# A change to a kernel

A Trainium2 kernel in raw Bass for eight cores. Each change is traced through the code before it is run; then its result is given, and at the end why.

## The inputs

From the reference program:

~~~python
kernel_name = 'mk_seq_preln_d1_jaxref_1024_db268a'
def setup_inputs(seed: int = 0):
    np.random.seed(seed)
    _w = jnp.asarray
    def _L0_attn_setup():
        import jax, jax.numpy as jnp
        import numpy as np
        NUM_HEADS = 1
        LN_EPS = 1e-05
        key = jax.random.key(seed)
        ks = jax.random.split(key, 4)
        B, L, D = (8, 4096, 1024)
        x = jax.random.normal(ks[0], (B, L, D), dtype=jnp.float32)
        qkv_w = jax.random.normal(ks[1], (3 * D, D), dtype=jnp.float32) * np.float32(np.sqrt(1.0 / D))
        qkv_b = jnp.zeros((3 * D,), dtype=jnp.float32)
        proj_w = jax.random.normal(ks[2], (D, D), dtype=jnp.float32) * np.float32(np.sqrt(1.0 / D))
        proj_b = jnp.zeros((D,), dtype=jnp.float32)
        return {'x': x, 'norm_w': jnp.ones((D,), dtype=jnp.float32), 'norm_b': jnp.zeros((D,), dtype=jnp.float32), 'qkv_w': qkv_w, 'qkv_b': qkv_b, 'proj_w': proj_w, 'proj_b': proj_b}
    _L0_attn_in = _L0_attn_setup()
    def _L0_ffn_setup():
        import jax, jax.numpy as jnp
        import numpy as np
        MANT_BITS = 8
        _PWL_X = jnp.linspace(-4.0, 4.0, 33, dtype=jnp.float32)
        _PWL_Y = 0.5 * _PWL_X * (1.0 + jax.lax.erf(_PWL_X / jnp.sqrt(jnp.float32(2.0))))
        def float2fix(x, mantissa_bits):
            s = jnp.float32(2.0 ** mantissa_bits)
            q = jnp.round(x * s) / s
            return x + jax.lax.stop_gradient(q - x)
        def pwlin_gelu_basic(x, mantissa_bits_in, mantissa_bits_out):
            xq = float2fix(x, mantissa_bits_in)
            y = jnp.interp(xq, _PWL_X, _PWL_Y)
            y = jnp.where(xq > 4.0, xq, jnp.where(xq < -4.0, jnp.float32(0.0), y))
            return float2fix(y, mantissa_bits_out)
        key = jax.random.key(seed)
        k_x, k_w1, k_b1, k_w2, k_b2 = jax.random.split(key, 5)
        dim, ff_dim = (1024, 4096)
        B, S = (32, 512)
        sc1 = 1.0 / np.sqrt(dim)
        sc2 = 1.0 / np.sqrt(ff_dim)
        return {'x': jax.random.normal(k_x, (B, S, dim), dtype=jnp.float32), 'w1': jax.random.uniform(k_w1, (dim, ff_dim), jnp.float32, -sc1, sc1), 'b1': jax.random.uniform(k_b1, (ff_dim,), jnp.float32, -sc1, sc1), 'w2': jax.random.uniform(k_w2, (ff_dim, dim), jnp.float32, -sc2, sc2), 'b2': jax.random.uniform(k_b2, (dim,), jnp.float32, -sc2, sc2)}
    _L0_ffn_in = _L0_ffn_setup()
    _d = {
        "L0_attn_x": _L0_attn_in["x"],
        "L0_attn_norm_w": _L0_attn_in["norm_w"],
        "L0_attn_norm_b": _L0_attn_in["norm_b"],
        "L0_attn_qkv_w": _L0_attn_in["qkv_w"],
        "L0_attn_qkv_b": _L0_attn_in["qkv_b"],
        "L0_attn_proj_w": _L0_attn_in["proj_w"],
        "L0_attn_proj_b": _L0_attn_in["proj_b"],
        "L0_ffn_w1": _L0_ffn_in["w1"],
        "L0_ffn_b1": _L0_ffn_in["b1"],
        "L0_ffn_w2": _L0_ffn_in["w2"],
        "L0_ffn_b2": _L0_ffn_in["b2"],
    }
    _x0 = _d["L0_attn_x"]
    _d["L0_attn_x"] = jax.random.normal(jax.random.fold_in(jax.random.key(seed), 1), (16, 2048, 1024), dtype=_x0.dtype)
    del _x0
    return _d
~~~

## The kernel

This version passes the check below. Parts that the changes do not touch are left out, as marked.

~~~python
import contextlib
import numpy as np
import ml_dtypes
import concourse.bass as bass
import concourse.mybir as mybir
from concourse.bass_utils import run_bass_kernel_spmd
F32 = mybir.dt.float32
BF16 = mybir.dt.bfloat16
I32 = mybir.dt.int32
AF = mybir.ActivationFunctionType
ALU = mybir.AluOpType
AX = mybir.AxisListType
T = 4096
TB = 2048
NB = 16
D = 1024
FF = 4096
NF = 32
LAG = 4
SCALE = float(np.float32(1.0) / np.float32(np.sqrt(np.float32(2048.0))))
EPS = 1e-5
BASE = 1152
CAP = 229344
OFF_Z = BASE
OFF_WQ = OFF_Z + 32768
OFF_WK = OFF_WQ + 16384
OFF_P = OFF_WK + 16384
OFF_GW = OFF_P + 16384
OFF_WV = OFF_GW + 16384
OFF_TM = OFF_WV + 16384
OFF_ZT = OFF_TM + 16384
OFF_N = OFF_ZT + 32768
OFF_EZ = OFF_N + 16384
OFF_RING = OFF_EZ + 4096
OFF_RB = OFF_RING + 6 * 4096
OFF_NW = OFF_RB + 4096
OFF_ROWS = OFF_NW + 4096
OFF_BVR = OFF_ROWS + 4096
OFF_SMALL = OFF_BVR + 2048
DTB = {F32: 4, BF16: 2, I32: 4}
LO = [0, 1, 2, 3]
HI = [4, 5, 6, 7]
XB = [LO, HI]
YB = [HI, LO]
G_GROUPS = [(0, 512, 1024, 0, 0), (1, 640, 1024, 1, 0), (7, 896, 1024, 1, 384), (2, 768, 1024, 2, 0),
            (6, 768, 1024, 2, 256), (3, 896, 1024, 3, 0), (5, 640, 1024, 3, 128), (3, 384, 896, 4, 0),
            (2, 256, 768, 5, 0), (4, 512, 1024, 6, 0), (1, 128, 640, 7, 0), (0, 0, 512, 8, 0)]
G_BANK = [[0, 1, 2, 3, 7, 6, 0, 5, 4], [3, 4, 5, 6, 7, 0, 1, 2, 3]]
TR_PLACE = {7: (1, 0), 6: (2, 0), 5: (3, 0), 4: (0, 0), 3: (0, 512), 2: (3, 640), 1: (2, 768)}
def build_program():
    nc = bass.Bass("TRN2", target_bir_lowering=False, dynamic_dma_scratch_size=1024)
    def din(name, shape, dtype=F32):
        return nc.dram_tensor(name, shape, dtype, kind="ExternalInput").ap()
# ... lines 54 to 69 left out
    ys = nc.dram_tensor("ys", [T, D], F32, kind="ExternalOutput").ap()
    zscr = nc.dram_tensor("zscr", [T, D], BF16, kind="Internal").ap()
    z2scr = nc.dram_tensor("z2scr", [T, D], BF16, kind="Internal").ap()
    x1scr = nc.dram_tensor("x1scr", [T, D], F32, kind="Internal").ap()
    with contextlib.ExitStack() as stack:
        E = stack.enter_context
        def sb(name, shape, dtype, off):
            need = DTB[dtype]
            for s_ in shape[1:]:
                need *= s_
            assert off + need <= CAP, (name, off, need)
            return nc.alloc_sbuf_tensor_at(name, list(shape), dtype, offset=off)
        Z = sb("Z", [128, 16, 1024], BF16, OFF_Z)
# ... lines 83 to 102 left out
        b2b = sb("b2b", [128, 1024], F32, OFF_RB)
# ... lines 104 to 106 left out
        bvr = sb("bvr", [128, 8, 128], BF16, OFF_BVR)
        w1 = sb("w1", [128, 32, 1024], BF16, OFF_Z)
        w2 = sb("w2", [128, 32, 1024], BF16, OFF_P)
        yt = sb("yt", [128, 32, 512], BF16, OFF_ZT)
        z2cm = [sb("z2cmA", [128, 8, 512], BF16, OFF_NW), sb("z2cmB", [128, 8, 512], BF16, OFF_RING)]
        ub = [sb(f"ub{i}", [128, 512], I32, OFF_RING + 8192 + 2048 * i) for i in range(2)]
        xh = [sb(f"xh{i}", [128, 512], F32, OFF_RING + 12288 + 2048 * i) for i in range(6)]
        kb = [sb(f"kb{i}", [128, 512], I32, OFF_N + 10240 * i) for i in range(2)]
        mb_ = [sb(f"mb{i}", [128, 512], F32, OFF_N + 10240 * i) for i in range(2)]
        ab = [sb(f"ab{i}", [128, 512], I32, OFF_N + 10240 * i + 2048) for i in range(2)]
        rb_ = [sb(f"rbits{i}", [128, 512], I32, OFF_N + 10240 * i + 4096) for i in range(2)]
        ga = [sb(f"ga{i}", [128, 512], F32, OFF_N + 10240 * i + 6144) for i in range(2)]
        gb = [sb(f"gb{i}", [128, 512], F32, OFF_N + 10240 * i + 8192) for i in range(2)]
        small_next = [OFF_SMALL]
        def small(name, shape, dtype=F32):
            need = DTB[dtype]
            for s_ in shape[1:]:
                need *= s_
            off = small_next[0]
            small_next[0] = off + (need + 31) // 32 * 32
            return sb(name, shape, dtype, off)
# ... lines 128 to 130 left out
        b1x = small("b1x", [128, 32])
# ... lines 132 to 156 left out
        c025 = small("c025", [128, 1])
        ones = small("ones", [128, 1])
        pf = E(nc.psum_tensor("pf", [128, 4096], F32))
        def bank(i, n=512, off=0):
            return pf[:, 512 * i + off:512 * i + off + n]
        def bank16(i):
            return pf[:, 512 * i:512 * (i + 1)].bitcast(BF16)
        names = ["d_const", "d_nwb", "d_nbb", "d_rows", "d_pb", "d_b2", "d_zst", "d_zt",
                 "pe_g", "pe_tr", "pe_t1", "pe_sum", "pe_mv", "pe_s", "pe_m", "pe_n", "pe_rb", "pe_out",
                 "pe_h", "pe_o",
                 "v_set", "v_bn", "v_st", "v_sr", "v_nms", "v_ap", "v_a12", "v_g", "v_t1", "v_sc", "v_col", "v_rows",
                 "v_max", "v_mb", "v_bv", "v_bvs", "v_bvr", "v_rc", "v_w", "v_m", "v_n", "v_rb",
                 "v_x1", "v_bn2", "v_st2", "v_sr2", "v_nms2", "v_ar", "v_mul", "v_h", "v_u", "v_o",
                 "a_sd", "a_z", "a_wq", "a_sdx", "a_tr", "a_t1", "a_exp", "a_m", "a_n", "a_tl", "a_sd2",
                 "a_z2", "a_k", "a_g", "a_i",
                 "g_acc", "g_wk", "g_p", "g_wv", "g_rb", "g_w1", "g_w2", "g_d", "g_b2"]
        S = {n: E(nc.semaphore(n)) for n in names}
        d_ring = [E(nc.semaphore(f"d_ring{i}")) for i in range(6)]
        d_x1st = [E(nc.semaphore(f"d_x1st{i}")) for i in range(4)]
        d_z2st = [E(nc.semaphore(f"d_z2st{i}")) for i in range(2)]
        d_z2cm = [E(nc.semaphore(f"d_z2cm{i}")) for i in range(2)]
        d_xh = [E(nc.semaphore(f"d_xh{i}")) for i in range(6)]
        d_out = [E(nc.semaphore(f"d_out{i}")) for i in range(6)]
        U_X0, U_WQ, U_WK, U_P, U_WV, U_X1 = 0, 16, 24, 32, 40, 48
        U_O = [64, 128]
        U_W1, U_W2A, U_W2B = 80, 112, 144
        def landed(eng, u):
            eng.wait_ge(d_ring[u % 6], 16 * (u // 6 + 1))
        def sync_program(s):
            def load(u, src):
                s.dma_start(out=ring[u % 6][:], in_=src).then_inc(d_ring[u % 6], 16)
            def store_z(t):
                s.dma_start(out=zscr[128 * t:128 * (t + 1), :], in_=Z[:, t % 16, :]).then_inc(S["d_zst"], 16)
            def load_zt(b):
                for j in range(8):
                    s.dma_start(out=zt[:, j, :], in_=zscr[TB * b:TB * (b + 1), 128 * j:128 * (j + 1)],
                                transpose=True).then_inc(S["d_zt"], 16)
            def load_z2cm(c):
                for j in range(8):
                    s.dma_start(out=z2cm[c % 2][:, j, :],
                                in_=z2scr[512 * c:512 * (c + 1), 128 * j:128 * (j + 1)],
                                transpose=True).then_inc(d_z2cm[c % 2], 16)
            def x_tile(g):
                return xs[128 * g:128 * (g + 1), :]
# ... lines 201 to 291 left out
            s.wait_ge(S["g_rb"], 32)
            s.dma_start(out=b2b[:], in_=b2b_h).then_inc(S["d_b2"], 16)
            for k in range(10):
                s.wait_ge(S["g_w2"], 16 + k + 1)
# ... lines 296 to 299 left out
            for i in range(2):
                s.wait_ge(d_z2st[i], 256)
            def half_tile(ap, c, k):
                r = 128 * (4 * c + k % 4)
                return ap[r:r + 128, 512 * (k // 4):512 * (k // 4 + 1)]
            for c in range(8):
                if c < 7:
                    if c >= 1:
                        s.wait_ge(S["pe_h"], 32 * c)
                    load_z2cm(c + 1)
                for k in range(6):
                    n = 8 * c + k
                    if n >= 6:
                        s.wait_ge(d_out[n % 6], 16 * (n // 6))
                    s.dma_start(out=xh[n % 6][:], in_=half_tile(x1scr, c, k)).then_inc(d_xh[n % 6], 16)
                for k in range(8):
                    n = 8 * c + k
                    s.wait_ge(S["v_o"], n + 1)
                    s.dma_start(out=half_tile(ys, c, k), in_=xh[n % 6][:]).then_inc(d_out[n % 6], 16)
                    if k in (2, 3):
                        n2 = 8 * c + k + 4
                        s.wait_ge(d_out[n2 % 6], 16 * (n2 // 6))
                        s.dma_start(out=xh[n2 % 6][:], in_=half_tile(x1scr, c, k + 4)).then_inc(d_xh[n2 % 6], 16)
            for i in range(6):
                s.wait_ge(d_out[i], 16 * len(range(i, 64, 6)))
        def tensor_program(t):
            def g_mm(b, idx, tile, start, stop):
                row, c0, c1, gb_, off = G_GROUPS[idx]
                first = off == 0
                return t.matmul(bank(G_BANK[b][gb_], c1 - c0, off), Z[:, tile, 128 * row:128 * (row + 1)],
                                Z[:, tile, c0:c1], start=start, stop=stop, skip_group_check=not first)
            def transposes(b, j):
                if j == 7 or b == 1:
                    t.wait_ge(S["d_const"], 48)
                bk, off = TR_PLACE[j]
                out = bank16(bk)
                for i in range(j):
                    mm = t.transpose(out[:, off + 128 * i:off + 128 * (i + 1)], gm[:, i, 128 * j:128 * (j + 1)],
                                     ident[:])
                mm.then_inc(S["pe_tr"], 1)
            def col_sums(b, bk):
                t.wait_ge(S["g_acc"], 15 * (b + 1))
                for j in range(8):
                    mm = t.matmul(bank(bk, 1, j), acc[:, 128 * j:128 * (j + 1)], ones[:], start=True, stop=True)
                mm.then_inc(S["pe_sum"], 1)
            def t1_tile(b, i):
# ... lines 346 to 348 left out
                if i >= 4:
                    q = i - 4
                    t.wait_ge(S["v_t1"] if q % 2 else S["a_t1"], 8 * b + q // 2 + 1)
                for j in range(8):
                    if b == 0 and h == 0 and d == 7:
# ... lines 354 to 388 left out
            def wait_m(b, i):
                t.wait_ge(S["v_m"] if i % 2 else S["a_m"], 8 * b + i // 2 + 1)
# ... lines 391 to 409 left out
            def wait_n_slot(b, s):
                if s in (8, 9):
                    t.wait_ge(S["v_rb"], 2 * b + s - 7)
                else:
                    j = s if s < 8 else s - 2
                    t.wait_ge(S["v_n"] if j % 2 else S["a_n"], 8 * b + j // 2 + 1)
# ... lines 416 to 447 left out
            def out_tile(b, m):
                g = 16 * b + m
                pair = YB[b][2 * (m % 2)]
                if m >= 2:
                    t.wait_ge(S["v_x1"], g - 1)
                for d in range(8):
                    for h in range(2):
                        mm = t.matmul(bank(pair + h), zt[:, d, 128 * m:128 * (m + 1)],
                                      nn[:, d, 512 * h:512 * (h + 1)], start=(d == 0), stop=(d == 7))
                mm.then_inc(S["pe_out"], 1)
            def wait_n_all(b):
                t.wait_ge(S["a_n"], 8 * (b + 1))
                t.wait_ge(S["v_n"], 8 * (b + 1))
                t.wait_ge(S["d_zt"], 128 * (b + 1))
# ... lines 462 to 527 left out
            for i in range(16):
                t1_tile(1, i)
            t.wait_ge(S["v_x1"], 16)
            matvecs(1)
            scores(1)
# ... lines 533 to 536 left out
            for m in range(16):
                out_tile(1, m)
            def w1_col(ft, j):
                o = 512 * (j % 2) + 128 * (ft % 4)
                return slice(o, o + 128)
            def ffn2(c, ft, tt, h, bk):
                return t.matmul(bank(bk), yt[:, ft, 128 * tt:128 * (tt + 1)], w2[:, ft, 512 * h:512 * (h + 1)],
                                start=(ft == 0), stop=(ft == 31))
            def ffn2_first(c, ft):
                t.wait_ge(S["a_i"], 32 * c + ft + 1)
                if c == 0:
                    t.wait_ge(S["g_w2"], ft + 1)
                for tt in range(4):
                    if ft == 0 and c >= 1:
                        t.wait_ge(S["v_u"], 8 * (c - 1) + 4 + tt + 1)
                    elif ft == 0 and tt == 0:
                        t.wait_ge(S["v_x1"], 32)
                    mm = ffn2(c, ft, tt, 0, XB[c % 2][tt])
                    if ft == 31:
                        mm.then_inc(S["pe_o"], 1)
            for c in range(8):
                hb = YB[c % 2]
                if c == 0:
                    t.wait_ge(S["g_w1"], 32)
                t.wait_ge(d_z2cm[c % 2], 128 * (c // 2 + 1))
                for ft in range(32):
                    n = 32 * c + ft
                    if ft >= 4:
                        t.wait_ge(S["a_k"], n - 3)
                    elif c >= 1:
                        t.wait_ge(S["v_u"], 8 * (c - 1) + ft + 1)
                    for j in range(8):
                        mm = t.matmul(bank(hb[ft % 4]), w1[:, 4 * (ft // 4) + j // 2, w1_col(ft, j)],
                                      z2cm[c % 2][:, j, :], start=(j == 0), stop=(j == 7))
                    mm.then_inc(S["pe_h"], 1)
                    if ft >= LAG:
                        ffn2_first(c, ft - LAG)
                t.wait_ge(S["a_k"], 32 * c + 29)
                for ft in range(32 - LAG):
                    ffn2(c, ft, 0, 1, hb[0])
                for ft in range(32 - LAG, 32):
                    ffn2_first(c, ft)
                for ft in range(32 - LAG, 32):
                    mm = ffn2(c, ft, 0, 1, hb[0])
                mm.then_inc(S["pe_o"], 1)
                t.wait_ge(S["a_k"], 32 * c + 32)
                for tt in range(1, 4):
                    for ft in range(32):
                        mm = ffn2(c, ft, tt, 1, hb[tt])
                    mm.then_inc(S["pe_o"], 1)
        def vector_program(v):
            v.memset(ceps[:], EPS)
            v.memset(ceps2[:], EPS * EPS)
            v.memset(c025[:], 0.25)
            v.memset(ones[:], 1.0).then_inc(S["v_set"], 1)
            def stats(g, u):
                landed(v, u)
                if g >= 2:
                    v.wait_ge(S["v_st"], g - 1)
                for h in range(2):
                    v.bn_stats(out=bn[g % 2][:, h, :], in_=ring[u % 6][:, 512 * h:512 * (h + 1)]
                               ).then_inc(S["v_bn"], 1)
                v.wait_ge(S["v_bn"], 2 * g + 2)
                v.bn_aggr(out=mv[:, g, :], in_=bn[g % 2][:]).then_inc(S["v_st"], 1)
            def finish_stats(g):
                v.wait_ge(S["a_sd"], g + 1)
                v.reciprocal(out=sr[:, g:g + 1], in_=sd[:, g:g + 1]).then_inc(S["v_sr"], 1)
                v.wait_ge(S["v_sr"], g + 1)
                v.scalar_tensor_tensor(out=nms[:, g:g + 1], in0=mv[:, g, 0:1], scalar=-1.0, in1=sr[:, g:g + 1],
                                       op0=ALU.mult, op1=ALU.mult).then_inc(S["v_nms"], 1)
            def residual_scales(b):
                o = slice(16 * b, 16 * (b + 1))
                v.wait_ge(S["a_sdx"], b + 1)
                v.reciprocal(out=sx[:, o], in_=sdx[:, o]).then_inc(S["v_ap"], 1)
                v.wait_ge(S["v_ap"], b + 1)
                v.tensor_scalar(out=A1[:, o], in0=sx[:, o], scalar1=1.0, scalar2=None, op0=ALU.add)
                v.scalar_tensor_tensor(out=A2[:, o], in0=mv[:, o, 0], scalar=-1.0, in1=sx[:, o],
                                       op0=ALU.mult, op1=ALU.mult).then_inc(S["v_a12"], 1)
            def gram_evict(b):
                if b == 0:
# ... lines 617 to 627 left out
            def t1_evict(b, i):
                h, d = i // 8, 7 - i % 8
                v.wait_ge(S["pe_t1"], 16 * b + i + 1)
                v.tensor_copy(out=t1m[:, d, 512 * h:512 * (h + 1)],
                              in_=bank(YB[b][3 - i % 4])).then_inc(S["v_t1"], 1)
# ... lines 633 to 675 left out
            def bias_v(j):
                u = U_WV + j
                landed(v, u)
                if j == 0:
                    v.wait_ge(S["d_nbb"], 16)
                v.scalar_tensor_tensor(out=junk[:], in0=ring[u % 6][:], scalar=1.0, in1=nbb[:], op0=ALU.mult,
                                       op1=ALU.mult, accum_out=bvn[:, j:j + 1]).then_inc(S["v_bv"], 1)
            def bias_v_rows():
                v.wait_ge(S["v_bv"], 8)
                v.tensor_tensor(out=bvs[:], in0=bvn[:], in1=bvc, op=ALU.add).then_inc(S["v_bvs"], 1)
                v.wait_ge(S["v_bvs"], 1)
                for j in range(8):
                    v.tensor_scalar(out=bvr[:, j, :], in0=ident[:], scalar1=0.0, scalar2=bvs[:, j:j + 1],
                                    op0=ALU.mult, op1=ALU.add).then_inc(S["v_bvr"], 1)
            def m_evict(b, i):
                v.wait_ge(S["pe_m"], 16 * b + i + 1)
                v.tensor_copy(out=mm_[:, i // 2, 512 * (i % 2):512 * (i % 2 + 1)],
                              in_=bank((XB[b] + YB[b])[i % 8])).then_inc(S["v_m"], 1)
            def n_evict(b, i):
                s = i if i < 8 else i + 2
                v.wait_ge(S["pe_n"], 16 * b + i + 1)
                v.tensor_scalar(out=nn[:, i // 2, 512 * (i % 2):512 * (i % 2 + 1)],
                                in0=bank((XB[b] + YB[b])[s % 8]), scalar1=nwc[:, i // 2:i // 2 + 1],
                                scalar2=None, op0=ALU.mult).then_inc(S["v_n"], 1)
            def rb_evict(b):
                v.wait_ge(S["d_pb"], 16 * (b + 1))
                for h in range(2):
                    v.wait_ge(S["pe_rb"], 2 * b + h + 1)
                    v.tensor_tensor(out=rbb[:, 512 * h:512 * (h + 1)], in0=bank(XB[b][h]),
                                    in1=rbb[:, 512 * h:512 * (h + 1)], op=ALU.add).then_inc(S["v_rb"], 1)
            def x1_tile(b, m):
                g = 16 * b + m
                pair = YB[b][2 * (m % 2)]
                v.wait_ge(S["pe_out"], g + 1)
                v.wait_ge(S["g_rb"], g + 1)
                v.tensor_tensor(out=xo[g % 4][:], in0=pf[:, 512 * pair:512 * pair + 1024], in1=xo[g % 4][:],
                                op=ALU.add).then_inc(S["v_x1"], 1)
            def x1_scale(g):
                v.wait_ge(S["a_sd2"], g + 1)
                v.reciprocal(out=sr2[:, g:g + 1], in_=sd2[:, g:g + 1]).then_inc(S["v_sr2"], 1)
                v.wait_ge(S["v_sr2"], g + 1)
                v.scalar_tensor_tensor(out=nms2[:, g:g + 1], in0=mv2[:, g, 0:1], scalar=-1.0, in1=sr2[:, g:g + 1],
                                       op0=ALU.mult, op1=ALU.mult).then_inc(S["v_nms2"], 1)
            def x1_stats(g):
                v.wait_ge(S["v_x1"], g + 1)
                if g >= 2:
                    v.wait_ge(S["v_st2"], g - 1)
                else:
                    v.wait_ge(S["v_st"], 32)
                for h in range(2):
                    v.bn_stats(out=bn[g % 2][:, h, :], in_=xo[g % 4][:, 512 * h:512 * (h + 1)]
                               ).then_inc(S["v_bn2"], 1)
                v.wait_ge(S["v_bn2"], 2 * g + 2)
                v.bn_aggr(out=mv2[:, g, :], in_=bn[g % 2][:]).then_inc(S["v_st2"], 1)
            def out_stage(b):
                for m in range(16):
                    x1_tile(b, m)
                    if m >= 1:
                        x1_scale(16 * b + m - 1)
                    x1_stats(16 * b + m)
                x1_scale(16 * b + 15)
# ... lines 737 to 789 left out
            out_stage(1)
            v.tensor_scalar(out=b1x[:], in0=b1c, scalar1=256.0, scalar2=None, op0=ALU.mult).then_inc(S["v_set"], 1)
            def split_bits(n):
                p = n % 2
                v.wait_ge(S["a_k"], n + 1)
                if n >= 2:
                    v.wait_ge(S["a_i"], n - 1)
                v.tensor_scalar(out=ab[p][:], in0=kb[p][:], scalar1=-64, scalar2=None, op0=ALU.bitwise_and)
                v.tensor_scalar(out=rb_[p][:], in0=kb[p][:], scalar1=63, scalar2=None,
                                op0=ALU.bitwise_and).then_inc(S["v_ar"], 1)
            def interpolate(n):
                p = n % 2
                v.wait_ge(S["g_d"], n + 1)
                v.scalar_tensor_tensor(out=mb_[p][:], in0=rb_[p][:], scalar=4.0, in1=gb[p][:], op0=ALU.mult,
                                       op1=ALU.mult).then_inc(S["v_mul"], 1)
                v.wait_ge(S["v_mul"], n + 1)
                v.scalar_tensor_tensor(out=ab[p][:], in0=ga[p][:], scalar=256.0, in1=mb_[p][:], op0=ALU.mult,
                                       op1=ALU.add).then_inc(S["v_h"], 1)
            def out_half(c, k):
                n = 8 * c + k
                h, tt = k // 4, k % 4
                bk = (YB if h else XB)[c % 2][tt]
                v.wait_ge(S["pe_o"], n + 1)
                if n == 0:
                    v.wait_ge(S["g_b2"], 1)
                    v.wait_ge(S["g_w2"], 32)
                if n >= 2:
                    v.wait_ge(S["v_o"], n - 1)
                v.tensor_tensor(out=ub[n % 2][:], in0=bank(bk), in1=b2b[:, 512 * h:512 * (h + 1)],
                                op=ALU.add).then_inc(S["v_u"], 1)
                v.wait_ge(S["v_u"], n + 1)
                v.wait_ge(d_xh[n % 6], 16 * (n // 6 + 1))
                v.scalar_tensor_tensor(out=xh[n % 6][:], in0=ub[n % 2][:], scalar=float(2.0 ** -8),
                                       in1=xh[n % 6][:], op0=ALU.mult, op1=ALU.add).then_inc(S["v_o"], 1)
            for c in range(8):
                for ft in range(33):
                    if ft < 32:
                        split_bits(32 * c + ft)
                    if ft >= 1:
                        interpolate(32 * c + ft - 1)
                for k in range(8):
                    out_half(c, k)
        def scalar_program(a):
            a.wait_ge(S["v_set"], 1)
            def std(g):
                a.wait_ge(S["v_st"], g + 1)
                a.activation(out=sd[:, g:g + 1], in_=mv[:, g, 1:2], func=AF.Sqrt, bias=ceps2[:],
                             scale=float(1.0 + EPS)).then_inc(S["a_sd"], 1)
            def normalise(g, u):
                a.wait_ge(S["v_nms"], g + 1)
                landed(a, u)
                if g == 16:
                    a.wait_ge(S["pe_g"], 12)
                    a.wait_ge(S["d_zst"], 256)
                    a.wait_ge(S["g_acc"], 15)
                a.activation(out=Z[:, g % 16, :], in_=ring[u % 6][:], func=AF.Identity, bias=nms[:, g:g + 1],
                             scale=sr[:, g:g + 1]).then_inc(S["a_z"], 1)
            def std_residual(b):
                o = slice(16 * b, 16 * (b + 1))
                a.wait_ge(S["v_st"], 16 * (b + 1))
                a.activation(out=sdx[:, o], in_=mv[:, o, 1], func=AF.Sqrt, bias=ceps[:],
                             scale=1.0).then_inc(S["a_sdx"], 1)
            def mirror(b, j):
                bk, off = TR_PLACE[j]
                a.wait_ge(S["pe_tr"], 7 * b + 8 - j)
                a.activation(out=gm[:, j, 0:128 * j], in_=bank16(bk)[:, off:off + 128 * j], func=AF.Copy,
                             scale=1.0).then_inc(S["a_tr"], 1)
            def t1_evict(b, i):
                h, d = i // 8, 7 - i % 8
                a.wait_ge(S["pe_t1"], 16 * b + i + 1)
                a.activation(out=t1m[:, d, 512 * h:512 * (h + 1)], in_=bank(YB[b][3 - i % 4]), func=AF.Copy,
                             scale=1.0).then_inc(S["a_t1"], 1)
            def exponentials(b):
                if b == 0:
# ... lines 864 to 876 left out
            def m_evict(b, i):
                a.wait_ge(S["pe_m"], 16 * b + i + 1)
                a.activation(out=mm_[:, i // 2, 512 * (i % 2):512 * (i % 2 + 1)],
                             in_=bank((XB[b] + YB[b])[i % 8]), func=AF.Copy, scale=1.0).then_inc(S["a_m"], 1)
            def n_evict(b, i):
                s = i if i < 8 else i + 2
                a.wait_ge(S["pe_n"], 16 * b + i + 1)
                if i == 0:
                    a.wait_ge(S["v_bv"], 8)
                    a.wait_ge(S["v_rows"], 4 * (b + 1))
                a.activation(out=nn[:, i // 2, 512 * (i % 2):512 * (i % 2 + 1)],
                             in_=bank((XB[b] + YB[b])[s % 8]), func=AF.Copy,
                             scale=nwc[:, i // 2:i // 2 + 1]).then_inc(S["a_n"], 1)
# ... lines 890 to 902 left out
            def std2(g):
                a.wait_ge(S["v_st2"], g + 1)
                a.activation(out=sd2[:, g:g + 1], in_=mv2[:, g, 1:2], func=AF.Sqrt, bias=ceps[:],
                             scale=1.0).then_inc(S["a_sd2"], 1)
            def normalise2(b, g):
                m = g - 16 * b
                a.wait_ge(S["v_nms2"], g + 1)
                if m == 0:
                    a.wait_ge(S["pe_sum"], 2)
                    a.wait_ge(S["v_w"], 8 * (b + 1))
                if m >= 2:
                    a.wait_ge(d_z2st[g % 2], 128 * b + 16 * (m // 2))
                a.activation(out=z2b[g % 2][:], in_=xo[g % 4][:], func=AF.Identity, bias=nms2[:, g:g + 1],
                             scale=sr2[:, g:g + 1]).then_inc(S["a_z2"], 1)
            def out_stage(b):
                residual(b, 0)
                residual(b, 1)
                for m in range(17):
                    if m + 2 < 16:
                        residual(b, m + 2)
                    if m < 16:
                        std2(16 * b + m)
                    if m >= 1:
                        normalise2(b, 16 * b + m - 1)
                    if b == 0 and m == 2:
                        for j in (7, 6, 5, 4):
                            mirror(1, j)
                    if b == 0 and m == 4:
                        for j in (3, 2, 1):
                            mirror(1, j)
# ... lines 933 to 972 left out
            a.wait_ge(S["v_set"], 2)
            a.wait_ge(d_z2st[0], 256)
            a.wait_ge(d_z2st[1], 256)
            for c in range(8):
                for ft in range(34):
                    if ft < 32:
                        n = 32 * c + ft
                        p = n % 2
                        a.wait_ge(S["pe_h"], n + 1)
                        if n >= 2:
                            a.wait_ge(S["v_h"], n - 1)
                        a.activation(out=kb[p][:], in_=bank(YB[c % 2][ft % 4]), func=AF.Identity,
                                     bias=b1x[:, ft:ft + 1], scale=256.0).then_inc(S["a_k"], 1)
                    if 1 <= ft < 33:
                        n = 32 * c + ft - 1
                        p = n % 2
                        a.wait_ge(S["v_ar"], n + 1)
                        a.activation(out=ga[p][:], in_=ab[p][:], func=AF.Gelu, scale=float(2.0 ** -8))
                        a.activation(out=gb[p][:], in_=ab[p][:], func=AF.Gelu, bias=c025[:],
                                     scale=float(2.0 ** -8)).then_inc(S["a_g"], 1)
                    if ft >= 2:
                        n = 32 * c + ft - 2
                        p = n % 2
                        a.wait_ge(S["v_h"], n + 1)
                        a.activation(out=yt[:, ft - 2, :], in_=ab[p][:], func=AF.Copy,
                                     scale=1.0).then_inc(S["a_i"], 1)
        def gpsimd_program(g_):
            def accumulate(b):
                if b == 1:
                    g_.wait_ge(S["v_w"], 8)
                for k in range(15):
                    t0 = k + 1
                    g_.wait_ge(S["a_z"], 16 * b + t0 + 1)
                    if k >= 1:
                        g_.wait_ge(S["g_acc"], 15 * b + k)
                    g_.tensor_tensor(out=acc[:], in0=Z[:, 0, :] if k == 0 else acc[:], in1=Z[:, t0, :],
                                     op=ALU.add).then_inc(S["g_acc"], 1)
            def cast(dst, u, sem):
                landed(g_, u)
                g_.tensor_copy(out=dst, in_=ring[u % 6][:]).then_inc(S[sem], 1)
            def add_rows(b):
                g_.wait_ge(S["v_rb"], 2 * (b + 1))
                for m in range(16):
                    g = 16 * b + m
                    g_.wait_ge(S["a_tl"], g + 1)
                    g_.tensor_tensor(out=xo[g % 4][:], in0=xo[g % 4][:], in1=rbb[:],
                                     op=ALU.add).then_inc(S["g_rb"], 1)
            accumulate(0)
            for j in range(8):
                cast(wk[:, j, :], U_WK + j, "g_wk")
            for j in range(8):
                cast(pw[:, j, :], U_P + j, "g_p")
            for j in range(8):
                cast(wv[:, j, :], U_WV + j, "g_wv")
            accumulate(1)
            add_rows(0)
            g_.wait_ge(S["pe_g"], 24)
            g_.wait_ge(S["d_zst"], 512)
            for k in range(32):
                if k == 16:
                    g_.wait_ge(S["pe_mv"], 8)
                if k == 24:
                    g_.wait_ge(S["pe_s"], 16)
                cast(w1[:, k, :], U_W1 + k, "g_w1")
            g_.wait_ge(S["pe_m"], 32)
            for k in range(16):
                cast(w2[:, k, :], U_W2A + k, "g_w2")
            add_rows(1)
            g_.wait_ge(S["pe_n"], 32)
            for k in range(8):
                cast(w2[:, 16 + k, :], U_W2B + k, "g_w2")
            for i in range(4):
                g_.wait_ge(d_x1st[i], 128)
            g_.wait_ge(S["a_z2"], 32)
            cast(w2[:, 24, :], U_W2B + 8, "g_w2")
            g_.wait_ge(S["d_b2"], 16)
            g_.tensor_scalar(out=b2b[:], in0=b2b[:], scalar1=256.0, scalar2=None, op0=ALU.mult).then_inc(S["g_b2"], 1)
            for n in range(256):
                p = n % 2
                g_.wait_ge(S["a_g"], n + 1)
                g_.tensor_tensor(out=gb[p][:], in0=gb[p][:], in1=ga[p][:], op=ALU.subtract).then_inc(S["g_d"], 1)
                if n < 7:
                    cast(w2[:, 25 + n, :], U_W2B + 9 + n, "g_w2")
        blk = E(nc.Block())
# ... lines 1057 to 1062 left out
_CACHE = {}
def kernel(L0_attn_x, L0_attn_norm_w, L0_attn_norm_b, L0_attn_qkv_w, L0_attn_qkv_b,
           L0_attn_proj_w, L0_attn_proj_b, L0_ffn_w1, L0_ffn_b1, L0_ffn_w2, L0_ffn_b2):
    def f32(a):
        return np.ascontiguousarray(np.asarray(a, dtype=np.float32))
# ... lines 1068 to 1071 left out
    w1, b1, w2, b2 = f32(L0_ffn_w1), f32(L0_ffn_b1), f32(L0_ffn_w2), f32(L0_ffn_b2)
    def bcast(row):
        return np.ascontiguousarray(np.broadcast_to(row[None, :], (128, D)))
    def col(vec):
        return vec.reshape(-1, 128).T
# ... lines 1077 to 1104 left out
~~~

## The check

Each version is built for the chip and then run in the instruction-level simulator with its race detector on. The run must end, and the outputs must be finite and agree with the reference within bounds. A version can fail by a data race, a semaphore race, a deadlock, NaN or inf, wrong values, a read of memory that it has not written, or a refusal by the build. The simulator fills memory that was never written with NaN and refuses most reads of bytes that still belong to an earlier tile.

## Change 1, to the kernel above

~~~diff
--- before.py
+++ after.py
@@ -107,16 +107,15 @@
         bvr = sb("bvr", [128, 8, 128], BF16, OFF_BVR)
         w1 = sb("w1", [128, 32, 1024], BF16, OFF_Z)
         w2 = sb("w2", [128, 32, 1024], BF16, OFF_P)
-        yt = sb("yt", [128, 32, 512], BF16, OFF_ZT)
+        yt = sb("yt", [128, 8, 4, 4, 128], BF16, OFF_ZT)
         z2cm = [sb("z2cmA", [128, 8, 512], BF16, OFF_NW), sb("z2cmB", [128, 8, 512], BF16, OFF_RING)]
         ub = [sb(f"ub{i}", [128, 512], I32, OFF_RING + 8192 + 2048 * i) for i in range(2)]
         xh = [sb(f"xh{i}", [128, 512], F32, OFF_RING + 12288 + 2048 * i) for i in range(6)]
-        kb = [sb(f"kb{i}", [128, 512], I32, OFF_N + 10240 * i) for i in range(2)]
-        mb_ = [sb(f"mb{i}", [128, 512], F32, OFF_N + 10240 * i) for i in range(2)]
-        ab = [sb(f"ab{i}", [128, 512], I32, OFF_N + 10240 * i + 2048) for i in range(2)]
-        rb_ = [sb(f"rbits{i}", [128, 512], I32, OFF_N + 10240 * i + 4096) for i in range(2)]
-        ga = [sb(f"ga{i}", [128, 512], F32, OFF_N + 10240 * i + 6144) for i in range(2)]
-        gb = [sb(f"gb{i}", [128, 512], F32, OFF_N + 10240 * i + 8192) for i in range(2)]
+        kb = [sb(f"kb{i}", [128, 512], I32, OFF_N + 2048 * i) for i in range(3)]
+        hb_off = [OFF_N + 6144, OFF_N + 8192, OFF_N + 10240, OFF_BVR]
+        rbits = [sb(f"rbits{i}", [128, 512], I32, hb_off[i]) for i in range(4)]
+        ga = [sb(f"ga{i}", [128, 512], F32, OFF_N + 12288 + 2048 * i) for i in range(2)]
+        gb = [sb(f"gb{i}", [128, 512], F32, OFF_N + 16384 + 2048 * i) for i in range(2)]
         small_next = [OFF_SMALL]
         def small(name, shape, dtype=F32):
             need = DTB[dtype]
@@ -163,10 +162,10 @@
             return pf[:, 512 * i:512 * (i + 1)].bitcast(BF16)
         names = ["d_const", "d_nwb", "d_nbb", "d_rows", "d_pb", "d_b2", "d_zst", "d_zt",
                  "pe_g", "pe_tr", "pe_t1", "pe_sum", "pe_mv", "pe_s", "pe_m", "pe_n", "pe_rb", "pe_out",
-                 "pe_h", "pe_o",
+                 "pe_h", "pe_y", "pe_o",
                  "v_set", "v_bn", "v_st", "v_sr", "v_nms", "v_ap", "v_a12", "v_g", "v_t1", "v_sc", "v_col", "v_rows",
                  "v_max", "v_mb", "v_bv", "v_bvs", "v_bvr", "v_rc", "v_w", "v_m", "v_n", "v_rb",
-                 "v_x1", "v_bn2", "v_st2", "v_sr2", "v_nms2", "v_ar", "v_mul", "v_h", "v_u", "v_o",
+                 "v_x1", "v_bn2", "v_st2", "v_sr2", "v_nms2", "v_bits", "v_ar", "v_mul", "v_h", "v_u", "v_o",
                  "a_sd", "a_z", "a_wq", "a_sdx", "a_tr", "a_t1", "a_exp", "a_m", "a_n", "a_tl", "a_sd2",
                  "a_z2", "a_k", "a_g", "a_i",
                  "g_acc", "g_wk", "g_p", "g_wv", "g_rb", "g_w1", "g_w2", "g_d", "g_b2"]
@@ -302,24 +301,22 @@
             def half_tile(ap, c, k):
                 r = 128 * (4 * c + k % 4)
                 return ap[r:r + 128, 512 * (k // 4):512 * (k // 4 + 1)]
-            for c in range(8):
-                if c < 7:
-                    if c >= 1:
-                        s.wait_ge(S["pe_h"], 32 * c)
-                    load_z2cm(c + 1)
-                for k in range(6):
-                    n = 8 * c + k
-                    if n >= 6:
-                        s.wait_ge(d_out[n % 6], 16 * (n // 6))
-                    s.dma_start(out=xh[n % 6][:], in_=half_tile(x1scr, c, k)).then_inc(d_xh[n % 6], 16)
-                for k in range(8):
-                    n = 8 * c + k
-                    s.wait_ge(S["v_o"], n + 1)
-                    s.dma_start(out=half_tile(ys, c, k), in_=xh[n % 6][:]).then_inc(d_out[n % 6], 16)
-                    if k in (2, 3):
-                        n2 = 8 * c + k + 4
-                        s.wait_ge(d_out[n2 % 6], 16 * (n2 // 6))
-                        s.dma_start(out=xh[n2 % 6][:], in_=half_tile(x1scr, c, k + 4)).then_inc(d_xh[n2 % 6], 16)
+            def load_half(n):
+                if n >= 6:
+                    s.wait_ge(d_out[n % 6], 16 * (n // 6))
+                s.dma_start(out=xh[n % 6][:], in_=half_tile(x1scr, n // 8, n % 8)).then_inc(d_xh[n % 6], 16)
+            load_z2cm(1)
+            for n in range(4):
+                load_half(n)
+            for n in range(64):
+                c, k = n // 8, n % 8
+                if k == 0 and c < 6:
+                    s.wait_ge(S["pe_h"], 32 * (c + 1))
+                    load_z2cm(c + 2)
+                if n + 4 < 64:
+                    load_half(n + 4)
+                s.wait_ge(S["v_o"], n + 1)
+                s.dma_start(out=half_tile(ys, c, k), in_=xh[n % 6][:]).then_inc(d_out[n % 6], 16)
             for i in range(6):
                 s.wait_ge(d_out[i], 16 * len(range(i, 64, 6)))
         def tensor_program(t):
@@ -539,51 +536,70 @@
             def w1_col(ft, j):
                 o = 512 * (j % 2) + 128 * (ft % 4)
                 return slice(o, o + 128)
-            def ffn2(c, ft, tt, h, bk):
-                return t.matmul(bank(bk), yt[:, ft, 128 * tt:128 * (tt + 1)], w2[:, ft, 512 * h:512 * (h + 1)],
-                                start=(ft == 0), stop=(ft == 31))
-            def ffn2_first(c, ft):
+            H_BANKS, HALF1_BANKS = [4, 5], [6, 7]
+            def y_tile(c, ft, tt):
+                q, r = ft // 8, ft % 8
+                return yt[:, r, q, tt, :] if c % 2 == 0 else yt[:, r, tt, q, :]
+            def ffn1(c, ft):
+                n = 32 * c + ft
+                if n >= 2:
+                    t.wait_ge(S["a_k"], n - 1)
+                for j in range(8):
+                    mm = t.matmul(bank(H_BANKS[n % 2]), w1[:, 4 * (ft // 4) + j // 2, w1_col(ft, j)],
+                                  z2cm[c % 2][:, j, :], start=(j == 0), stop=(j == 7))
+                mm.then_inc(S["pe_h"], 1)
+            def first_half(c, ft):
                 t.wait_ge(S["a_i"], 32 * c + ft + 1)
                 if c == 0:
                     t.wait_ge(S["g_w2"], ft + 1)
                 for tt in range(4):
                     if ft == 0 and c >= 1:
-                        t.wait_ge(S["v_u"], 8 * (c - 1) + 4 + tt + 1)
+                        t.wait_ge(S["v_u"], 8 * (c - 1) + tt + 1)
                     elif ft == 0 and tt == 0:
                         t.wait_ge(S["v_x1"], 32)
-                    mm = ffn2(c, ft, tt, 0, XB[c % 2][tt])
+                    mm = t.matmul(bank(tt), y_tile(c, ft, tt), w2[:, ft, 0:512], start=(ft == 0), stop=(ft == 31))
                     if ft == 31:
                         mm.then_inc(S["pe_o"], 1)
+            def second_half(c, tt, r):
+                if r == 0:
+                    if tt >= 2:
+                        t.wait_ge(S["v_u"], 8 * c + 4 + tt - 1)
+                    elif c >= 1:
+                        t.wait_ge(S["v_u"], 8 * (c - 1) + 4 + tt + 3)
+                if tt == 0:
+                    t.wait_ge(S["a_i"], 32 * c + 24 + r + 1)
+                for q in range(4):
+                    mm = t.matmul(bank(HALF1_BANKS[tt % 2]), y_tile(c, 8 * q + r, tt), w2[:, 8 * q + r, 512:1024],
+                                  start=(r == 0 and q == 0), stop=(r == 7 and q == 3))
+                mm.then_inc(S["pe_y"], 1)
             for c in range(8):
-                hb = YB[c % 2]
                 if c == 0:
                     t.wait_ge(S["g_w1"], 32)
                 t.wait_ge(d_z2cm[c % 2], 128 * (c // 2 + 1))
                 for ft in range(32):
-                    n = 32 * c + ft
-                    if ft >= 4:
-                        t.wait_ge(S["a_k"], n - 3)
-                    elif c >= 1:
-                        t.wait_ge(S["v_u"], 8 * (c - 1) + ft + 1)
-                    for j in range(8):
-                        mm = t.matmul(bank(hb[ft % 4]), w1[:, 4 * (ft // 4) + j // 2, w1_col(ft, j)],
-                                      z2cm[c % 2][:, j, :], start=(j == 0), stop=(j == 7))
-                    mm.then_inc(S["pe_h"], 1)
-                    if ft >= LAG:
-                        ffn2_first(c, ft - LAG)
-                t.wait_ge(S["a_k"], 32 * c + 29)
-                for ft in range(32 - LAG):
-                    ffn2(c, ft, 0, 1, hb[0])
-                for ft in range(32 - LAG, 32):
-                    ffn2_first(c, ft)
-                for ft in range(32 - LAG, 32):
-                    mm = ffn2(c, ft, 0, 1, hb[0])
-                mm.then_inc(S["pe_o"], 1)
-                t.wait_ge(S["a_k"], 32 * c + 32)
-                for tt in range(1, 4):
-                    for ft in range(32):
-                        mm = ffn2(c, ft, tt, 1, hb[tt])
-                    mm.then_inc(S["pe_o"], 1)
+                    ffn1(c, ft)
+                    if c >= 1:
+                        second_half(c - 1, ft // 8, ft % 8)
+                    if ft < LAG:
+                        if c >= 1:
+                            first_half(c - 1, 32 - LAG + ft)
+                    elif ft == LAG + 2:
+                        first_half(c, 0)
+                        first_half(c, 1)
+                    elif ft == LAG + 3:
+                        first_half(c, 2)
+                        first_half(c, 3)
+                    elif ft >= LAG + 4:
+                        first_half(c, ft - LAG)
+            for r in range(4):
+                second_half(7, 0, r)
+            for ft in range(32 - LAG, 32):
+                first_half(7, ft)
+            for r in range(4, 8):
+                second_half(7, 0, r)
+            for tt in range(1, 4):
+                for r in range(8):
+                    second_half(7, tt, r)
         def vector_program(v):
             v.memset(ceps[:], EPS)
             v.memset(ceps2[:], EPS * EPS)
@@ -790,45 +806,54 @@
             out_stage(1)
             v.tensor_scalar(out=b1x[:], in0=b1c, scalar1=256.0, scalar2=None, op0=ALU.mult).then_inc(S["v_set"], 1)
             def split_bits(n):
-                p = n % 2
                 v.wait_ge(S["a_k"], n + 1)
-                if n >= 2:
-                    v.wait_ge(S["a_i"], n - 1)
-                v.tensor_scalar(out=ab[p][:], in0=kb[p][:], scalar1=-64, scalar2=None, op0=ALU.bitwise_and)
-                v.tensor_scalar(out=rb_[p][:], in0=kb[p][:], scalar1=63, scalar2=None,
+                if n >= 4:
+                    v.wait_ge(S["a_i"], n - 3)
+                v.tensor_scalar(out=rbits[n % 4][:], in0=kb[n % 3][:], scalar1=63, scalar2=None,
+                                op0=ALU.bitwise_and).then_inc(S["v_bits"], 1)
+                v.wait_ge(S["v_bits"], n + 1)
+                v.tensor_scalar(out=kb[n % 3][:], in0=kb[n % 3][:], scalar1=-64, scalar2=None,
                                 op0=ALU.bitwise_and).then_inc(S["v_ar"], 1)
             def interpolate(n):
-                p = n % 2
                 v.wait_ge(S["g_d"], n + 1)
-                v.scalar_tensor_tensor(out=mb_[p][:], in0=rb_[p][:], scalar=4.0, in1=gb[p][:], op0=ALU.mult,
-                                       op1=ALU.mult).then_inc(S["v_mul"], 1)
+                v.scalar_tensor_tensor(out=gb[n % 2][:], in0=rbits[n % 4][:], scalar=4.0, in1=gb[n % 2][:],
+                                       op0=ALU.mult, op1=ALU.mult).then_inc(S["v_mul"], 1)
                 v.wait_ge(S["v_mul"], n + 1)
-                v.scalar_tensor_tensor(out=ab[p][:], in0=ga[p][:], scalar=256.0, in1=mb_[p][:], op0=ALU.mult,
-                                       op1=ALU.add).then_inc(S["v_h"], 1)
-            def out_half(c, k):
-                n = 8 * c + k
-                h, tt = k // 4, k % 4
-                bk = (YB if h else XB)[c % 2][tt]
-                v.wait_ge(S["pe_o"], n + 1)
+                v.scalar_tensor_tensor(out=rbits[n % 4][:], in0=ga[n % 2][:], scalar=256.0, in1=gb[n % 2][:],
+                                       op0=ALU.mult, op1=ALU.add).then_inc(S["v_h"], 1)
+            def out_half(n):
+                c, h, tt = n // 8, (n % 8) // 4, n % 4
+                if h == 0:
+                    v.wait_ge(S["pe_o"], 4 * c + tt + 1)
+                else:
+                    v.wait_ge(S["pe_y"], 32 * c + 8 * (tt + 1))
                 if n == 0:
                     v.wait_ge(S["g_b2"], 1)
                     v.wait_ge(S["g_w2"], 32)
                 if n >= 2:
                     v.wait_ge(S["v_o"], n - 1)
-                v.tensor_tensor(out=ub[n % 2][:], in0=bank(bk), in1=b2b[:, 512 * h:512 * (h + 1)],
-                                op=ALU.add).then_inc(S["v_u"], 1)
+                v.tensor_tensor(out=ub[n % 2][:], in0=bank(6 + tt % 2 if h else tt),
+                                in1=b2b[:, 512 * h:512 * (h + 1)], op=ALU.add).then_inc(S["v_u"], 1)
                 v.wait_ge(S["v_u"], n + 1)
                 v.wait_ge(d_xh[n % 6], 16 * (n // 6 + 1))
                 v.scalar_tensor_tensor(out=xh[n % 6][:], in0=ub[n % 2][:], scalar=float(2.0 ** -8),
                                        in1=xh[n % 6][:], op0=ALU.mult, op1=ALU.add).then_inc(S["v_o"], 1)
-            for c in range(8):
-                for ft in range(33):
-                    if ft < 32:
-                        split_bits(32 * c + ft)
-                    if ft >= 1:
-                        interpolate(32 * c + ft - 1)
-                for k in range(8):
-                    out_half(c, k)
+            for n in range(257):
+                if n < 256:
+                    split_bits(n)
+                if n >= 1:
+                    interpolate(n - 1)
+                c, ft = n // 32, n % 32
+                if n < 256:
+                    if c >= 2 and ft == 0:
+                        out_half(8 * (c - 2) + 7)
+                    elif c >= 1 and ft in (4, 5):
+                        out_half(8 * (c - 1) + 2 * (ft - 4))
+                        out_half(8 * (c - 1) + 2 * (ft - 4) + 1)
+                    elif c >= 1 and ft in (8, 16, 24):
+                        out_half(8 * (c - 1) + 3 + ft // 8)
+            for n in range(55, 64):
+                out_half(n)
         def scalar_program(a):
             a.wait_ge(S["v_set"], 1)
             def std(g):
@@ -973,29 +998,30 @@
             a.wait_ge(S["v_set"], 2)
             a.wait_ge(d_z2st[0], 256)
             a.wait_ge(d_z2st[1], 256)
-            for c in range(8):
-                for ft in range(34):
-                    if ft < 32:
-                        n = 32 * c + ft
-                        p = n % 2
-                        a.wait_ge(S["pe_h"], n + 1)
-                        if n >= 2:
-                            a.wait_ge(S["v_h"], n - 1)
-                        a.activation(out=kb[p][:], in_=bank(YB[c % 2][ft % 4]), func=AF.Identity,
-                                     bias=b1x[:, ft:ft + 1], scale=256.0).then_inc(S["a_k"], 1)
-                    if 1 <= ft < 33:
-                        n = 32 * c + ft - 1
-                        p = n % 2
-                        a.wait_ge(S["v_ar"], n + 1)
-                        a.activation(out=ga[p][:], in_=ab[p][:], func=AF.Gelu, scale=float(2.0 ** -8))
-                        a.activation(out=gb[p][:], in_=ab[p][:], func=AF.Gelu, bias=c025[:],
-                                     scale=float(2.0 ** -8)).then_inc(S["a_g"], 1)
-                    if ft >= 2:
-                        n = 32 * c + ft - 2
-                        p = n % 2
-                        a.wait_ge(S["v_h"], n + 1)
-                        a.activation(out=yt[:, ft - 2, :], in_=ab[p][:], func=AF.Copy,
-                                     scale=1.0).then_inc(S["a_i"], 1)
+            for n in range(258):
+                if n < 256:
+                    a.wait_ge(S["pe_h"], n + 1)
+                    if n >= 3:
+                        a.wait_ge(S["a_g"], n - 2)
+                    a.activation(out=kb[n % 3][:], in_=bank(4 + n % 2), func=AF.Identity,
+                                 bias=b1x[:, n % 32:n % 32 + 1], scale=256.0).then_inc(S["a_k"], 1)
+                if 1 <= n < 257:
+                    e = n - 1
+                    a.wait_ge(S["v_ar"], e + 1)
+                    if e >= 2:
+                        a.wait_ge(S["v_h"], e - 1)
+                    a.activation(out=ga[e % 2][:], in_=kb[e % 3][:], func=AF.Gelu, scale=float(2.0 ** -8))
+                    a.activation(out=gb[e % 2][:], in_=kb[e % 3][:], func=AF.Gelu, bias=c025[:],
+                                 scale=float(2.0 ** -8)).then_inc(S["a_g"], 1)
+                if n >= 2:
+                    e = n - 2
+                    c, q, r = e // 32, e % 32 // 8, e % 8
+                    a.wait_ge(S["v_h"], e + 1)
+                    if c >= 1:
+                        a.wait_ge(S["pe_y"], e - 31)
+                    a.activation(out=yt[:, r, q, :, :] if c % 2 == 0 else yt[:, r, :, q, :],
+                                 in_=rbits[e % 4][:].rearrange("p (a b) -> p a b", a=4), func=AF.Copy,
+                                 scale=1.0).then_inc(S["a_i"], 1)
         def gpsimd_program(g_):
             def accumulate(b):
                 if b == 1:
@@ -1048,9 +1074,9 @@
             g_.wait_ge(S["d_b2"], 16)
             g_.tensor_scalar(out=b2b[:], in0=b2b[:], scalar1=256.0, scalar2=None, op0=ALU.mult).then_inc(S["g_b2"], 1)
             for n in range(256):
-                p = n % 2
                 g_.wait_ge(S["a_g"], n + 1)
-                g_.tensor_tensor(out=gb[p][:], in0=gb[p][:], in1=ga[p][:], op=ALU.subtract).then_inc(S["g_d"], 1)
+                g_.tensor_tensor(out=gb[n % 2][:], in0=gb[n % 2][:], in1=ga[n % 2][:],
+                                 op=ALU.subtract).then_inc(S["g_d"], 1)
                 if n < 7:
                     cast(w2[:, 25 + n, :], U_W2B + 9 + n, "g_w2")
         blk = E(nc.Block())
~~~

### Trace

1. The hunks in diff order.
 - SBUF: `yt` becomes [128,8,4,4,128] at OFF_ZT. `kb` becomes three slots, `rbits` four (the last at OFF_BVR), `ga` and `gb` two each. `ab` and `mb_` go.
 - Names: `pe_y` and `v_bits` are added.
 - Sync: `load_half(n)` runs four ahead; `load_z2cm(c+2)` comes at n=8c.
 - PE: FFN1 uses banks 4,5, the first half banks 0..3, the second half banks 6,7. The second half of chunk c-1 is spread through chunk c.
 - DVE: `split_bits`, `interpolate`, `out_half` and one flat loop of 257.
 - ACT: a flat loop of 258 with permuted `yt` writes. Pool: only indices are rewritten.

2. Bytes. `kb` takes N+0..6144, `rbits[0..2]` N+6144..12288, `ga` N+12288..16384, `gb` N+16384..20480, which ends at OFF_EZ+4096 as before. `rbits[3]` is 512*4 = 2048 bytes, exactly `bvr` (8*128*2), ending at OFF_SMALL. `yt` is 8*4*4*128*2 = 32768, as before. `bvr` is built for attention. Its readers are in unprinted lines; any PE reader precedes FFN1, and DVE writes `rbits[3]` after `a_k`>=4, which follows `pe_h`>=4. ACT first writes `yt` after `pe_h`>=3, behind all `zt` matmuls. The Trainium skill's TensorE page says matmuls complete in program order, so both overlays are ordered.

3. FFN1 banks. `ffn1` waits `a_k`>=n-1, the eviction of tile n-2 from the same bank. n=2 waits 1, n=255 waits 254. The first two tiles use banks 4,5 unguarded. `out_tile(1)` uses `YB[1]`=LO, banks 0..3, and the old code also started tiles 0..3 in banks 4..7 without a wait at that point. Banks 6,7 are first written later, so they are covered by the same attention evictions.

4. kb/rbits lifetimes. ACT overwrites `kb[n%3]` after `a_g`>=n-2, so both Gelus of n-3 are done. Those Gelus followed `v_ar`, hence both DVE accesses. In `split_bits` the read of bits 0..5 finishes (`v_bits`>=n+1) before `kb` is masked in place. `rbits[n%4]` is rewritten after `a_i`>=n-3, the copy of tile n-4. `interpolate` multiplies in place in `gb`, waits `v_mul`>=n+1, then overwrites `rbits`, whose last reader was that multiply. ACT rewrites `ga/gb[e%2]` after `v_h`>=e-1, tile e-2. The arithmetic is the old one in other buffers, with the same dtypes (I32 result, F32 factors).

5. Does the permuted `yt` overwrite live data? Even chunks store [r,q,tt], odd ones [r,tt,q]. Chunk 1, e=32 (q=0,r=0) writes yt[0,:,0,:]: the old tiles with tt=0 and ft=0,8,16,24. `pe_y`>=e-31=1 is `second_half(0,0,0)`, which read exactly those. For e=45 (q=1,r=5) the target is yt[5,:,1,:] and the wait is 14 = 8*1+5+1, `second_half(0,1,5)`. Chunk 2, e=64 writes yt[0,0,:,:], odd tiles with tt=0,r=0; the wait 33 is `second_half(1,0,0)`. e=255 waits 224, all seven chunks.

6. Could a first-half read still be outstanding? `first_half(c-1,28..31)` runs in trips ft=0..3 of chunk c and reads r=4..7. Writes to r=4 need at least `second_half(c-1,0,4)` in trip 4, later on PE. For r<4 the first-half reads end at ft=27 in chunk c-1. This suspicion closes.

7. Readers of `yt`. `second_half(c,0,r)` waits `a_i`>=32c+24+r+1, which covers 8q+r up to 24+r. tt>=1 follows on PE. `w2` for c=0: r=0..3 needs index 27 at most, and `first_half(0,27)` already waited `g_w2`>=28. r=4 comes after `first_half(0,31)` waited 32. The write and read indices match: odd writes yt[r,:,q,:] with a=tt, read as yt[r,tt,q,:].

8. Output banks. `first_half(c,0)` waits `v_u`>=8(c-1)+tt+1, the eviction of bank tt. `second_half` with tt=2 waits 8c+5, out 8c+4 from bank 6; tt=3 waits 8c+6, bank 7. Next chunk tt=0 waits 8(c-1)+7, out 8(c-1)+6 from bank 6; tt=1 waits 8c, bank 7. DVE reads after `pe_o` 4c+tt+1 or `pe_y` 32c+8(tt+1), the last matmul of each group. No bank has two engines on it.

9. Deadlock, chunk c>=1. DVE trip 32c+4 waits `pe_o`>=4(c-1)+1, from PE trip 3. That trip needs `a_i`>=32c, which ACT gives in trip 32c+1, needing `pe_h`>=32c+2 and `v_h`>=32c from DVE trip 32c. All of these are earlier. PE trip 6 starts banks 0..3 and needs `v_u` for four halves, done by DVE trip 32c+5, needing `pe_h`>=32c+6, available. Trip 6 also needs `a_i`>=32c+2 and trip 7 `a_i`>=32c+4, ACT trip 32c+5, with `pe_y` far enough along.
 PE trip 16 needs the eviction in DVE trip 32c+8, after `pe_y` 32(c-1)+8 in PE trip 7. Trip 24 needs DVE trip 32c+16. Out 8(c-2)+7 in DVE trip 32c needs `pe_y` 32(c-1), from PE trip 31 of the previous chunk. No cycle.

10. Steady pipeline. `ffn1` n needs ACT trip n-2. The trip before it writes e=n-5 and needs `v_h`>=n-4 from DVE trip n-4, `a_k`>=n-3 and Pool tile n-5. `split_bits(n)` needs `a_i`>=n-3, ACT trip n-2. All precede.

11. Tail. DVE does outs 0..54 in the loop (c=7: 47, then 48..54), then 55..63. PE `second_half(7,0,0)` waits `v_u` 55, out 54 in DVE trip 248. tt=1 waits 56, out 55, which waits `pe_y`>=224. tt=2 waits 61, out 60, after `pe_y` 232. ACT trip 257 gives `a_i` 256 for `first_half(7,31)`. Every group gets 32 matmuls.

12. Sync. `load_half(n+4)` waits the store of n-2; n=2 loads half 6 after `d_out[0]`>=16. Load 8..11 comes in iterations 4..7, before out 8 is due. Iteration 8 waits `pe_h`>=64, which needs only chunk 1, loaded at the start. It then loads chunk 3 into z2cmB. `v_o`>=8 comes from DVE trip 64, needing `pe_h` 65 of chunk 2, loaded in iteration 0 after `pe_h`>=32. Iteration 40 loads chunk 7. Each reload follows all reads of its buffer.
 Are the ring overlays at the first `load_z2cm(1)` and `xh0` safe from the last `w2` casts? Lines 296 to 299 are not printed; both keep the old position behind them, and fewer halves are loaded at once. `ub` still has `g_w2`>=32.

13. Legality. PSUM is read by ACT and DVE only, each DVE op has one PSUM input, and Pool stays in SBUF. The rearranged [128,4,128] operands match in shape and step along the free dim. Two more semaphores remain below the 256 on the core, of which some are reserved.

14. No fault was found. The riskiest new access is the ACT write of chunk c's `yt` over chunk c-1's tiles; `a.wait_ge(S["pe_y"], e - 31)` with the alternating layout closes it. The unprinted lines leave a small remainder of doubt. The forecast is a pass.

Verdict before the run: it passes the check (chance of passing: 91 in 100).

### Result

The version passed the check. It also gave the right result on a Trainium2 chip.

## Why change 1 passed

A near version deadlocked:

~~~text
DeadlockException: Deadlock detected!
simulate(): machine quiescent with 5 timeline(s) still parked — deadlock:
  Core 0: PE waits for SP, SP waits for DVE, DVE waits for ACT, ACT waits for PE.
  Core 0: PE is stuck at I-4631 (EventSemaphore, just before kernel.py:548): d_z2cm0 (Sem190) is 128 and must be >= 256. SP I-715 (DmaTransposeAnt, kernel.py:195) would add 16, but comes 3 instructions after I-712, where SP is stuck; 23 more instructions would add to it.
[cut]
~~~

From that version to this one:

~~~diff
--- before.py
+++ after.py
@@ -311,7 +311,7 @@
             for n in range(64):
                 c, k = n // 8, n % 8
-                if k == 0 and 1 <= c < 7:
-                    s.wait_ge(S["pe_h"], 32 * c)
-                    load_z2cm(c + 1)
+                if k == 0 and c < 6:
+                    s.wait_ge(S["pe_h"], 32 * (c + 1))
+                    load_z2cm(c + 2)
                 if n + 4 < 64:
                     load_half(n + 4)
@@ -572,7 +572,5 @@
                     mm = t.matmul(bank(HALF1_BANKS[tt % 2]), y_tile(c, 8 * q + r, tt), w2[:, 8 * q + r, 512:1024],
                                   start=(r == 0 and q == 0), stop=(r == 7 and q == 3))
-                mm.then_inc(S["pe_o"] if r == 7 else S["pe_y"], 1)
-                if r == 7:
-                    t.nop().then_inc(S["pe_y"], 1)
+                mm.then_inc(S["pe_y"], 1)
             for c in range(8):
                 if c == 0:
@@ -825,6 +823,9 @@
                                        op0=ALU.mult, op1=ALU.add).then_inc(S["v_h"], 1)
             def out_half(n):
-                h, tt = (n % 8) // 4, n % 4
-                v.wait_ge(S["pe_o"], n + 1)
+                c, h, tt = n // 8, (n % 8) // 4, n % 4
+                if h == 0:
+                    v.wait_ge(S["pe_o"], 4 * c + tt + 1)
+                else:
+                    v.wait_ge(S["pe_y"], 32 * c + 8 * (tt + 1))
                 if n == 0:
                     v.wait_ge(S["g_b2"], 1)
~~~

The riskiest place is the one SP queue, which both reloads `z2cm` and stores the outputs. Here half 7 of chunk 0 is emitted only in DVE trip 64 (`if c >= 2 and ft == 0`). That trip first waits for `a_k` 65, hence for `pe_h` 65, a chunk 2 tile. PE starts chunk 2 only after `t.wait_ge(d_z2cm[c % 2], 128 * (c // 2 + 1))`, which is 256 on `d_z2cm0`.

The near version loaded chunk 2 at n=8, behind the n=7 store, whose wait is `v_o` >= 8. So SP waits for DVE, DVE for ACT, ACT for PE and PE for SP. The message gives this ring, with `d_z2cm0` at 128 against 256. One transpose plus 23 more makes 24, the three even reloads (chunks 2, 4 and 6). The printed part of the message does not name SP's wait, but the code does. Stuck instruction I-712 is three before the first transpose of chunk 2. The store of n=7 and the `pe_h` wait lie between them, so I-712 is `v_o` >= 8.

This version issues `load_z2cm(c + 2)` at n=8c. Chunk 2 is loaded at n=0, before any store wait. `s.wait_ge(S["pe_h"], 32 * (c + 1))` still keeps the reload behind chunk c's reads of that buffer. The deciding rule comes from the code: SP's waits block everything behind them. The chip run of this version was also right.

The trace in hindsight. The forecast was right. Step 12 decided it: "`v_o`>=8 comes from DVE trip 64, needing `pe_h` 65 of chunk 2, loaded in iteration 0". That is the exact dependency on which the near version closed its ring. Steps 5 to 8 and 11 close the `yt` overlay and the output banks, and their counts hold on recount. Step 2 rests on left-out lines for the readers of `bvr`, and step 12 for the waits behind the ring overlays. The passing run raised nothing on either overlay, which settles those doubts for the check; for the chip there is only the correct result.

To carry over. When output work is deferred into later chunks, check each input reload that sits behind an output store on the same issuing queue: the store must not need a tile that only that reload makes possible.
